# A change to a kernel

A Trainium2 kernel in raw Bass. Each change is traced through the code before it is run; then its result is given, and at the end why.

## The inputs

From the reference program:

~~~python
kernel_name = 'mk_macaron_d1_jaxref_r8_068b1b'
_drawn_inputs = setup_inputs
def setup_inputs(seed: int=0):
    np.random.seed(seed)
    _w = jnp.asarray
    def _L0_attn_setup():
        import jax, jax.numpy as jnp
        import numpy as np
        HEADS = 16
        PHI = (1.0 + np.sqrt(5.0)) / 2.0
        def phi_bias(L):
            pos = jnp.arange(L, dtype=jnp.float32) * PHI % 1.0
            dist = jnp.abs(pos[:, None] - pos[None, :])
            return jnp.log(jnp.exp(-dist) + 1e-08)
        key = jax.random.key(seed)
        k1, k2, k3, k4 = jax.random.split(key, 4)
        B, L, D = (2, 256, 128)
        x = jax.random.normal(k1, (B, L, D), dtype=jnp.float32)
        w_qkv = jax.random.normal(k2, (D, 3 * D), dtype=jnp.float32) * D ** (-0.5)
        w_proj = jax.random.normal(k3, (D, D), dtype=jnp.float32) * D ** (-0.5)
        b_proj = jax.random.normal(k4, (D,), dtype=jnp.float32) * 0.01
        return {'x': x, 'w_qkv': w_qkv, 'w_proj': w_proj, 'b_proj': b_proj}
    _L0_attn_in = _L0_attn_setup()
    def _L0_ffn_setup():
        import jax, jax.numpy as jnp
        import numpy as np
        DIM = 128
        HIDDEN = 512
        E = 8
        B, S = (2, 512)
        key = jax.random.key(seed)
        ks = jax.random.split(key, 8)
        sd = 1.0 / np.sqrt(DIM)
        sh = 1.0 / np.sqrt(HIDDEN)
        return {'x': jax.random.normal(ks[0], (B, S, DIM), dtype=jnp.float32), 'router_w': jax.random.uniform(ks[1], (DIM, E), jnp.float32, -sd, sd), 'router_b': jax.random.uniform(ks[2], (E,), jnp.float32, -sd, sd), 'w1': jax.random.uniform(ks[3], (E, DIM, 2 * HIDDEN), jnp.float32, -sd, sd), 'b1': jax.random.uniform(ks[4], (E, 2 * HIDDEN), jnp.float32, -sd, sd), 'w2': jax.random.uniform(ks[5], (E, HIDDEN, DIM), jnp.float32, -sh, sh), 'b2': jax.random.uniform(ks[6], (E, DIM), jnp.float32, -sh, sh)}
    _L0_ffn_in = _L0_ffn_setup()
    _d = {'L0_attn_x': _L0_attn_in['x'], 'L0_attn_w_qkv': _L0_attn_in['w_qkv'], 'L0_attn_w_proj': _L0_attn_in['w_proj'], 'L0_attn_b_proj': _L0_attn_in['b_proj'], 'L0_ffn_router_w': _L0_ffn_in['router_w'], 'L0_ffn_router_b': _L0_ffn_in['router_b'], 'L0_ffn_w1': _L0_ffn_in['w1'], 'L0_ffn_b1': _L0_ffn_in['b1'], 'L0_ffn_w2': _L0_ffn_in['w2'], 'L0_ffn_b2': _L0_ffn_in['b2']}
    _x0 = _d['L0_attn_x']
    _d['L0_attn_x'] = jax.random.normal(jax.random.fold_in(jax.random.key(seed), 1), (4, 1024, 128), dtype=_x0.dtype)
    del _x0
    return _d
def setup_inputs(seed=0):
    import zlib
    import numpy as np
    out = dict(_drawn_inputs(seed))
    spreads = {}
    factors = {'L0_attn_b_proj': 3.85, 'L0_ffn_b1': 3.219}
    for name, (base, spread) in spreads.items():
        noise = np.random.default_rng([zlib.crc32(name.encode()), seed]).standard_normal(out[name].shape)
        drawn = base * np.exp(spread * noise) if base else spread * noise
        out[name] = jnp.asarray(drawn.astype(out[name].dtype))
    for name, factor in factors.items():
        out[name] = (out[name] * factor).astype(out[name].dtype)
    return out
~~~

## The kernel

This version passes the check below. Parts that the changes do not touch are left out, as marked.

~~~python
from contextlib import ExitStack
import concourse.bass as bass
from concourse import mybir
P = 128
D = 128
B, L = 4, 1024
NTOK = B * L
NT = NTOK // P
HEADS, DH = 16, 8
NHEAD = B * HEADS
E, HID = 8, 512
ET = NT + E - 1
REGION = NTOK + P
SPARE = E - 1
ROW = 2 * D + 1
W1 = 2 * HID + 2 * HID // P
KT = L // P
HALF = 512
# ... lines 19 to 29 left out
SLOTSTEP = DH * DIMSTEP
BATCHSTEP = len(KSEQ) * SLOTSTEP
PBLK = L
LEAD = 3
XBUF = 4
# ... lines 35 to 37 left out
ACT = mybir.ActivationFunctionType
AX = mybir.AxisListType
F32 = mybir.dt.float32
# ... lines 41 to 47 stand in the diff
        self.nc, self.ctx = nc, ctx
    def sb(self, name, shape, dt=F32):
        return self.ctx.enter_context(self.nc.sbuf_tensor(name, shape, dt))
    def ps(self, name, shape, dt=F32):
        return self.ctx.enter_context(self.nc.psum_tensor(name, shape, dt))
    def sem(self, name):
        return self.ctx.enter_context(self.nc.semaphore(name))
def scatter_group(nc, pool, d, g, n):
    row = ROW
    for t in range(4 * n, 4 * n + 4):
        pool.indirect_dma_start(
            out=d.sorted[g.turn], out_offset=bass.IndirectOffsetOnAxis(ap=g.pos[:, t:t + 1], axis=0),
# ... lines 60 to 113 stand in the diff
        m = Mem(nc, ctx)
        def sem(name):
            return m.sem(f"s_{name}_first")
        def sb(name, shape, dt=F32):
            return m.sb(f"{name}_first", shape, dt)
# ... lines 119 to 124 left out
        s_var, s_std, s_xn, s_tp, s_xT, s_used = (
            sem(n) for n in ("var", "std", "xn", "tp", "xT", "used"))
        xn, xt = g.xn, g.xt
        s_src = [sem(f"src{n}") for n in range(groups)]
# ... lines 129 to 132 left out
        s_upto, s_rank, s_read, s_pos = sem("upto"), sem("rank"), sem("read"), sem("pos")
        plan = Plan(m, "first", psL[groups % 2])
        s_small = sem("small")
# ... lines 136 to 141 left out
        def _(sp):
            sp.dma_start(g.const[:, 0:C_DIAG], d.const[:, 0:C_DIAG]).then_inc(s_small, 16)
            sp.dma_start(g.wr[:], d.router_w).then_inc(s_small, 16)
            sp.dma_start(g.br[:], d.router_b.partition_broadcast(P)).then_inc(s_small, 16)
# ... lines 146 to 154 stand in the diff
            sp.dma_start(g.const[:, C_DIAG:], d.const[:, C_DIAG:]).then_inc(g.s_later, 16)
# ... lines 156 to 166 stand in the diff
            pool.wait_ge(g.s_put, 16 * NT)
        @block.vector
        def _(dve):
            def normalise(n):
                s = n % 2
                for j in range(4):
                    last = nc.vector.tensor_scalar(
                        xn[:, 4 * n + j, 0:D], xt[:, 4 * n + j, :],
                        mv[:, s, j, 0:1], rstd[:, s, j:j + 1], ALU.subtract, ALU.mult)
                last.then_inc(s_xn, 1)
# ... lines 177 to 240 left out
        def _(pe):
            pe.wait_ge(s_small, 3 * 16)
            def turn(n):
                s = n % 2
                pe.wait_ge(s_xn, n + 1)
                if n >= 2:
                    pe.wait_ge(s_xT, n - 1)
                for j in range(4):
                    last = nc.tensor.transpose(psT[s][:, j * D:(j + 1) * D], xn[:, 4 * n + j, 0:D], g.ident)
                last.then_inc(s_tp, 1)
            def use(n):
# ... lines 252 to 255 left out
                for j in range(4):
                    last = nc.tensor.matmul(psL[s][:, j * E:(j + 1) * E], xT[:, s, j * D:(j + 1) * D],
                                            g.wr[:], start=True, stop=True)
                last.then_inc(s_used, 1)
            def rank(n):
# ... lines 261 to 268 left out
                if n == groups - 1:
                    nc.tensor.matmul(psL[1 - s][:, 0:E], g.const[:, C_ONE:C_ONE + P], upto[:, s, :, 4],
                                     start=True, stop=True).then_inc(plan.s_cnt, 1)
# ... lines 272 to 278 left out
        def _(act):
            for t in range(-2, groups + 1):
# ... lines 281 to 284 left out
                        act.wait_ge(s_used, n - 1)
                    nc.scalar.copy(xT[:, s, :], psT[s][:]).then_inc(s_xT, 1)
                n, s = t + 2, t % 2
# ... lines 288 to 294 stand in the diff
        m = Mem(nc, ctx)
        def banks(name):
            return [m.ps(f"{name}{s}_attend", [P, HALF]) for s in range(2)]
# ... lines 298 to 304 left out
        s_src = [m.sem(f"s_src{n}_attend") for n in range(groups)]
        s_var, s_std, s_xn, s_tp, s_xT = (m.sem(f"s_{n}_attend") for n in ("var", "std", "xn", "tp", "xT"))
        s_prep, s_qk, s_vp, s_v = (m.sem(f"s_{n}_attend") for n in ("prep", "qk", "vp", "v"))
        s_hi, s_less1, s_mid, s_less2, s_lo = (
            m.sem(f"s_{n}_attend") for n in ("hi", "less1", "mid", "less2", "lo"))
# ... lines 310 to 317 left out
        def _(sp):
# ... lines 319 to 325 left out
            def store(n, z, slot, parts):
                hi = part[:, n % 2, z, 0, :]
                step = 0 if parts == "hh" else HALF
                src = bass.AP(tensor=hi.tensor, offset=hi.offset, ap=[list(hi.ap[0]), [step, len(parts)], [1, HALF]])
                to = bass.AP(tensor=d.qk.tensor,
                             offset=n // 2 * BATCHSTEP + slot * SLOTSTEP + z * L + n % 2 * HALF,
# ... lines 332 to 348 left out
        def _(dve):
# ... lines 350 to 388 left out
            def project(n, z):
                s = n % 2
                if z == 0:
                    pe.wait_ge(s_xT, n + 1)
                if n >= 2:
                    pe.wait_ge(s_lo, 2 * n - 3 + z)
                nc.tensor.matmul(psQ[z][s][:], g.wqkv[:, z * D:(z + 1) * D], xT[:, s, :],
                                 start=True, stop=True).then_inc(s_qk, 1)
# ... lines 397 to 457 left out
def phase_experts(nc, d, g, tag):
    to = d.results[tag]
    with ExitStack() as ctx:
        m = Mem(nc, ctx)
        xs = m.sb(f"xs{tag}", [P, XBUF, ROW])
        xb = m.sb(f"xb{tag}", [P, XBUF, D])
        ids = m.sb(f"ids{tag}", [P, XBUF], I32)
# ... lines 465 to 469 left out
        warm = m.sb(f"warm{tag}", [1, 1])
# ... lines 471 to 474 left out
        S = {n: m.sem(f"s_{n}{tag}") for n in
             ("xt", "xsT", "w1s", "h", "sig", "hid", "id", "yp", "y", "go")}
# ... lines 477 to 507 left out
        def _(pool):
            def step(i, r, at, q):
# ... lines 510 to 522 left out
        def _(pe):
            pe.wait_ge(g.s_w, 48)
            def step(i, r, at, q):
                s = r % 2
                if live(at, 0):
                    pe.wait_ge(S["xsT"], i + 1)
                    pe.wait_ge(S["w1s"], i + 1)
                    for a, (ps, used) in enumerate(((psG[s], "sig"), (psA[s], "hid"))):
                        if later(at, 0, 2):
                            pe.wait_ge(S[used], i - 1)
                        for c in range(4):
                            lo = (1 - a) * HID + c * P
                            last = nc.tensor.matmul(ps[:, c * P:(c + 1) * P], w1s[:, s, lo:lo + P],
# ... lines 536 to 543 left out
                if live(at, 1):
# ... lines 545 to 548 left out
                    for c in range(4):
                        last = nc.tensor.matmul(psY[1 - s][:, 0:D], hid[:, 1 - s, c * P:(c + 1) * P],
# ... lines 551 to 555 left out
        def _(dve):
            dve.wait_ge(g.s_w, 48)
            nc.vector.tensor_scalar(g.b2, g.b2, 0.5, None, ALU.mult)
            dve.drain()
            def expert(i):
                return dve.value_load(g.eid[0:1, bass.ds(i, 1)], min_val=0, max_val=E - 1)
            def step(i, r, at, q):
                s = r % 2
                if live(at, -1):
                    e = expert(i + 1)
                    if later(at, -1, 2):
                        dve.wait_ge(S["h"], 2 * i)
                        dve.wait_ge(S["hid"], i)
                    nc.vector.tensor_copy(w1s[:, 1 - s, :], g.w1[:, bass.ds(e * W1, W1)])\
                        .then_inc(S["w1s"], 1)
                    dve.wait_ge(s_xs[(r + 1) % XBUF], 16 * (q + (r + 1) // XBUF + 1))
                    if later(at, -1, XBUF):
# ... lines 573 to 580 stand in the diff
                    dve.wait_ge(S["yp"], i)
                    if later(at, 1, 2):
                        dve.wait_ge(s_st[1 - s], 16 * (2 * q + (r - 3) // 2 + 1))
                    last = nc.vector.scalar_tensor_tensor(
                        out=y[:, 1 - s, :], in0=psY[1 - s][:, 0:D], scalar=0.5, in1=more,
                        op0=ALU.mult, op1=ALU.add)
                    last.then_inc(S["y"], 1)
                if live(at, 0):
                    if later(at, 0, 2):
                        dve.wait_ge(S["yp"], i - 1)
                    for c in range(4):
                        if c == 0:
                            dve.wait_ge(S["h"], 2 * i + 2)
                            dve.wait_ge(S["sig"], i + 1)
                        last = nc.vector.scalar_tensor_tensor(
# ... lines 596 to 601 left out
        def _(act):
            nc.scalar.activation(warm[:], g.const[0:1, 0:1], ACT.Sigmoid)
            def step(i, r, at, q):
                s = r % 2
                if live(at, 0):
# ... lines 607 to 609 left out
                    for c in range(4):
                        b = 2 * HID + 4 + c
                        last = nc.scalar.activation(sig[:, s, c * P:(c + 1) * P],
# ... lines 613 to 621 left out
def load_den(sp, d, g, b):
    sums = d.sums.rearrange("(b h) e t -> b h e t", h=HEADS)
    sp.dma_start(g.den[:, b % 2, :], sums[b, :, DH, :].rearrange("h (k q) -> h k q", q=P))\
        .then_inc(g.s_den_in[b], 16)
def load_num(sp, d, g, b):
    sums = d.sums.rearrange("(b h) e t -> b h e t", h=HEADS)
    sp.dma_start(g.num[:, b % 2, :], sums[b, :, 0:DH, :]).then_inc(g.s_num_in[b], 16)
def store_rec(sp, d, g, b):
    sp.wait_ge(g.s_rec, b + 1)
    to = bass.AP(tensor=d.rec.tensor, offset=b * (HEADS * L), ap=[[P, P], [1, P]])
    sp.dma_start(to, g.rec[:, b % 2, :]).then_inc(g.s_rec_out[b], 16)
def load_rec(sp, d, g, b):
    sp.wait_ge(g.s_rec_out[b], 16)
    each = bass.AP(tensor=d.rec.tensor, offset=b * (HEADS * L), ap=[[L, HEADS], [0, DH], [1, L]])
    sp.dma_start(g.each[:, b % 2, :], each).then_inc(g.s_each[b], 16)
def load_max_parts(sp, d, g, head, batch, b):
    at = head * (2 * L) + batch * (BATCHSTEP - DIMSTEP)
# ... lines 639 to 643 left out
    at = head * (2 * L) + batch * (BATCHSTEP - DIMSTEP)
# ... lines 645 to 648 left out
def phase_attention_last(nc, d, g):
    with ExitStack() as ctx:
# ... lines 651 to 661 left out
        psE = [m.ps(f"psE{s}", [P, HALF]) for s in range(3)]
        psV = m.ps("psV", [P, HALF])
        s_mr = [m.sem(f"s_mr{n}") for n in range(NBUF)]
        s_one = m.sem("s_one")
        s_s, s_max = m.sem("s_s"), m.sem("s_max")
        s_mp, s_mt = m.sem("s_mp"), m.sem("s_mt")
        s_t, s_exp = m.sem("s_t"), m.sem("s_exp")
        s_diag, s_vst = m.sem("s_diag"), m.sem("s_vst")
        s_pv, s_ev = m.sem("s_pv"), m.sem("s_ev")
        s_os = g.s_os
        groups = NT // 4
        xn, xt = g.xn, g.xt
        aT, xT = m.sb("aT", [P, 2, HALF]), m.sb("xT_last", [P, 2, HALF])
        stats, mv = m.sb("stats_last", [P, 2, 4, 6]), m.sb("mv_last", [P, 2, 4, 2])
        var, std, rstd, less = (m.sb(f"{n}_last", [P, 2, 4]) for n in ("var", "std", "rstd", "less"))
        half_var, root = m.sb("half_var", [P, 4]), m.sb("root", [P, 4])
        bits = m.sb("bits", [P, 4], I32)
# ... lines 679 to 685 stand in the diff
        s_used, s_upto, s_rank, s_read, s_pos = (
            m.sem(f"s_{n}_last") for n in ("used", "upto", "rank", "read", "pos"))
        plan = Plan(m, "last", psL[groups % 2])
        block = ctx.enter_context(nc.Block())
        N = NHEAD
        ORDER = [0, 4, 1, 5, 2, 6, 3, 7]
        TURN = 16 * NBUF
        BANK = [n % 3 for n in range(TURN - 1)] + [1]
# ... lines 694 to 708 left out
        def is_group(n):
            return 0 <= n < groups
        def batch(q, r, head):
            return (q + (r + head) // NBUF) // (HEADS // NBUF)
# ... lines 713 to 718 stand in the diff
                    load_parts(sp, d, g, i + 2, batch(q, r, 2), (r + 2) % NBUF)
                if r % 2 == 1 and live(at, -2):
                    s = (r - 3) // 2 % 2
                    sp.wait_ge(s_ev, 2 * q + (r - 1) // 2)
                    for side in range(2):
# ... lines 724 to 729 stand in the diff
                    for u in range(4):
                        sp.dma_start(qop[b][MAX0:TROWS, :].rearrange("a (t q) -> a t q", q=P)
                                     [:, :, 32 * u:32 * u + 32],
                                     mrow[(r + 1) % 2][32 * u:32 * u + 2 * KT, :]).then_inc(s_mr[b], 16)
# ... lines 734 to 748 stand in the diff
                    store_rec(sp, d, g, 2)
                    load_rec(sp, d, g, 1)
                    sp.wait_ge(s_aT, 2)
                    load_num(sp, d, g, 2)
# ... lines 753 to 771 stand in the diff
            pe.wait_ge(s_one, 5)
            def step(i, r, at, q):
                def weigh(kt):
                    b = r % NBUF
                    for half in range(2):
                        n = 2 * kt + half
                        turn = 16 * b + n
# ... lines 779 to 781 left out
                        if later(at, 0, 1) or n >= BANK_AGE[turn]:
                            pe.wait_ge(s_exp, 16 * i + n + 1 - BANK_AGE[turn])
                        for c in range(4):
                            lo = kt * P + 32 * c
                            last = nc.tensor.matmul(psE[BANK[turn]][32 * c:32 * c + 32, :],
# ... lines 787 to 790 left out
                def score(n):
# ... lines 792 to 796 left out
                    for half in range(2):
                        lo = 32 * (u + half)
                        last = nc.tensor.matmul(psS[n % 2][:, half, :],
# ... lines 800 to 802 left out
                def gather(p):
# ... lines 804 to 811 left out
                    for k in (2 * p, 2 * p + 1):
                        for c in range(4):
                            at_c = k * PBLK + c * QUART
                            last = nc.tensor.matmul(
# ... lines 816 to 831 left out
            def project(n):
                pe.wait_ge(s_aT, n + 1)
                if n >= 1:
                    pe.wait_ge(s_x, n)
                for j in range(4):
                    last = nc.tensor.matmul(psO[:, j * D:(j + 1) * D], aT[:, n % 2, j * D:(j + 1) * D],
                                            g.wproj[:], start=True, stop=True)
                last.then_inc(s_o, 1)
            def turn(n):
                pe.wait_ge(s_xn, n + 1)
                if n >= 1:
                    pe.wait_ge(s_xT, n)
                for j in range(4):
                    last = nc.tensor.transpose(psT[:, j * D:(j + 1) * D], xn[:, 4 * n + j, 0:D], g.ident)
                last.then_inc(s_tp, 1)
            def use(n):
# ... lines 848 to 851 left out
                for j in range(4):
                    last = nc.tensor.matmul(psL[s][:, j * E:(j + 1) * E], xT[:, s, j * D:(j + 1) * D],
                                            g.wr[:], start=True, stop=True)
                last.then_inc(s_used, 1)
            def rank(n):
# ... lines 857 to 864 left out
                if n == groups - 1:
                    nc.tensor.matmul(psL[1 - s][:, 0:E], g.const[:, C_ONE:C_ONE + P], upto[:, s, :, 4],
                                     start=True, stop=True).then_inc(plan.s_cnt, 1)
            def between(at, p):
                if (at, p) == (N - 2, 0):
                    project(0)
                if (at, p) == (N - 2, 2):
                    project(1)
# ... lines 873 to 897 stand in the diff
            for s in range(2):
                nc.vector.memset(vst[s][:, :, DH:VW], 1.0).then_inc(s_one, 1)
            for s in range(2):
                nc.vector.memset(mpart[s][:, 2:4, :], 0.0).then_inc(s_one, 1)
            def step(i, r, at, q):
# ... lines 903 to 919 left out
            def reciprocals(b):
                dve.wait_ge(g.s_den_in[b], 16)
                if b >= 2:
                    dve.wait_ge(g.s_rec_out[b - 2], 16)
                nc.vector.reciprocal(g.rec[:, b % 2, :], g.den[:, b % 2, :]).then_inc(g.s_rec, 1)
            def divide(n):
# ... lines 926 to 936 stand in the diff
                    xt[:, 4 * n:4 * n + 4, :], psO.rearrange("p (j d) -> p j d", d=D),
                    xt[:, 4 * n:4 * n + 4, :], ALU.add).then_inc(s_x, 1)
            def normalise(n):
                s = n % 2
                for j in range(4):
                    last = nc.vector.tensor_scalar(
                        xn[:, 4 * n + j, 0:D], xt[:, 4 * n + j, :],
                        mv[:, s, j, 0:1], rstd[:, s, j:j + 1], ALU.subtract, ALU.mult)
                last.then_inc(s_xn, 1)
            def inverse_root(s):
                nc.vector.tensor_scalar(bits[:], var[:, s, :].bitcast(I32), 1, None, ALU.logical_shift_right)
                nc.vector.tensor_scalar(half_var[:], var[:, s, :], -0.5, None, ALU.mult)
                dve.drain()
# ... lines 950 to 966 left out
            for t in range(-2, groups + 1):
                turned, fresh, ahead = t + 1, t + 2, t + 3
# ... lines 969 to 973 left out
                if choose:
                    dve.wait_ge(s_used, t + 1)
                    nc.vector.tensor_tensor(
                        logit[:, s], psL[s][:, 0:4 * E].rearrange("p (j e) -> p j e", e=E),
                        g.br[:].unsqueeze(1).to_broadcast([P, 4, E]), ALU.add)
                dve.drain()
                if choose:
                    nc.vector.tensor_reduce(best[:, s], logit[:, s], AX.X, ALU.max)
# ... lines 982 to 987 stand in the diff
                if is_group(fresh):
                    for j in range(4):
                        nc.vector.bn_stats(stats[:, s, j, :], xt[:, 4 * fresh + j, :])
                if place:
                    dve.wait_ge(s_rank, t)
                    nc.vector.tensor_tensor(row[:, o], hot[:, o, :, 1:5].rearrange("p e j -> p j e"),
                                            psL[o][:, 4 * E:8 * E].rearrange("p (j e) -> p j e", e=E),
                                            ALU.mult).then_inc(s_read, 1)
                dve.drain()
# ... lines 997 to 1003 left out
                dve.drain()
# ... lines 1005 to 1009 left out
                if choose:
                    nc.vector.tensor_reduce(pick[:, s], eq[:, s], AX.X, ALU.min)
                    dve.drain()
                    nc.vector.tensor_tensor(hot[:, s, :, 1:5].rearrange("p e j -> p j e"), iota,
                                            pick[:, s].unsqueeze(2).to_broadcast([P, 4, E]), ALU.is_equal)
                    nc.vector.tensor_copy(hot[:, s, :, 0], upto[:, o, :, 4] if t else
                                          g.const[:, C_BASE:C_BASE + E])
                    dve.drain()
                    nc.vector.tensor_tensor_scan(
# ... lines 1019 to 1028 stand in the diff
                elif is_group(fresh):
                    dve.wait_ge(s_std, fresh + 1 - LEAD)
                    nc.vector.reciprocal(rstd[:, s, :], std[:, s, :])
                    dve.drain()
# ... lines 1033 to 1037 left out
        def _(act):
            def step(i, r, at, q):
                for n in range(16):
                    if live(at, 0):
                        act.wait_ge(s_t, 16 * i + n + 1)
                        if n == 0 and later(at, 0, 2):
                            act.wait_ge(s_pv, i - 1)
# ... lines 1045 to 1048 left out
                    if n == 0 and r % 2 == 1 and live(at, -2):
                        act.wait_ge(s_pv, i - 1)
                        s = (r - 3) // 2 % 2
                        if later(at, -3, 4):
                            act.wait_ge(s_os[s], 32 * (q + (r - 3) // 4))
# ... lines 1054 to 1061 left out
                nc.scalar.copy(xT[:, s, :], psT).then_inc(s_xT, 1)
            def between(at, p):
                if (at, p) == (N - 2, 3):
# ... lines 1065 to 1072 stand in the diff
                for j in range(4):
                    last = nc.scalar.activation(xn[:, 4 * n + j, 0:D], xt[:, 4 * n + j, :], ACT.Identity,
                                                bias=less[:, s, j:j + 1], scale=rstd[:, s, j:j + 1])
                last.then_inc(s_xn, 1)
            steps(act, step, -1, 66)
            for n in range(LEAD, groups):
                act.wait_ge(s_var, n + 1)
# ... lines 1080 to 1086 stand in the diff
            nc.gpsimd.memset(none[:], 0.0)
            x = g.xt
            nc.gpsimd.tensor_tensor(x, x, g.bproj[:].unsqueeze(1).to_broadcast([P, NT, D]), ALU.add)
            pool.drain()
            diag = g.const[:, C_DIAG:C_DIAG + KT * P].rearrange("p (k q) -> p k q", q=P)
            def step(i, r, at, q):
                if live(at, 1):
# ... lines 1094 to 1097 left out
                    if later(at, 0, 2):
                        pool.wait_ge(s_pv, i - 1)
                    nc.gpsimd.tensor_tensor(mp[:, 0, :], nm[:], none[:], ALU.add)
                    pool.drain()
                    nc.gpsimd.tensor_tensor(mp[:, 1, :], nm[:], mp[:, 0, :], ALU.subtract).then_inc(s_mp, 1)
                if live(at, 0):
                    if not live(at, 1):
                        pool.wait_ge(s_pv, i - 1)
                    nc.gpsimd.tensor_copy(
                        vst[r % 2][:, :, 0:DH].unsqueeze(1),
                        g.v[:, bass.ds(i, 1), :, :]).then_inc(s_vst, 1)
                    for h in range(2):
                        pool.wait_ge(s_exp, 16 * i + 8 * (h + 1))
                        dst = diag_blocks(prob[r % 2], h)
                        nc.gpsimd.tensor_tensor(dst, dst, diag[:, 4 * h:4 * h + 4, :],
                                                ALU.mult).then_inc(s_diag, 1)
            def diag_blocks(pr, h):
                full = pr[:, 0:P]
# ... lines 1116 to 1121 stand in the diff
            pool.wait_ge(g.s_put, 16 * NT)
class Names:
    pass
# ... lines 1125 to 1131 stand in the diff
    d.results = {"a": d.y, "b": out}
    d.sums = nc.dram_tensor("weighted_sums", (NHEAD, 32, L), F32, kind="Internal").ap()
    d.rec = nc.dram_tensor("reciprocals", (B, HEADS, L), F32, kind="Internal").ap()
    d.qk = nc.dram_tensor("qk_parts", (B, len(KSEQ), DH, HEADS, 2, L), BF16, kind="Internal").ap()
    with ExitStack() as ctx:
        m = Mem(nc, ctx)
        g.rows = m.sb("rows", [P, NT * ROW])
        g.xn = g.rows[:].rearrange("p (t r) -> p t r", r=ROW)
        g.xt = g.xn[:, :, D + 1:]
        g.const = m.sb("const", [P, C_END])
        g.ident = g.const[:, C_ID:C_ID + P]
        g.wr = m.sb("wr", [P, E])
        g.br = m.sb("br", [P, E])
# ... lines 1145 to 1154 stand in the diff
        with ExitStack() as ectx:
            em = Mem(nc, ectx)
            g.w1, g.w2 = em.sb("w1a", [P, E * W1])[:], em.sb("w2a", [P, E * HID])[:]
            g.b2 = em.sb("b2a", [P, E * D])[:]
# ... lines 1159 to 1162 left out
        with ExitStack() as actx:
            am = Mem(nc, actx)
            g.num, g.den = am.sb("num", [P, 2, L]), am.sb("den", [P, 2, P])
            g.each, g.rec = am.sb("each", [P, 2, L]), am.sb("rec", [P, 2, P])
            g.s_num_in, g.s_den_in, g.s_rec_out, g.s_each = (
                [am.sem(f"s_{n}{b}") for b in range(B)] for n in ("num_in", "den_in", "rec_out", "each"))
            g.s_rec = am.sem("s_rec")
            g.s_os = [am.sem(f"s_os{s}") for s in range(2)]
# ... lines 1171 to 1184 left out
def kernel(L0_attn_x, L0_attn_w_qkv, L0_attn_w_proj, L0_attn_b_proj, L0_ffn_router_w, L0_ffn_router_b,
# ... lines 1186 to 1201 left out
    qbias = np.zeros((6, KT, L), bf16)
    kbias = np.zeros((6 * KT + 2, L), bf16)
    for t in range(KT):
        sign = np.where(tile <= t, np.float32(1), np.float32(-1))
        for a, part in enumerate(parts(p)):
            qbias[a, t] = (sign * part.astype(np.float32)).astype(bf16)
            qbias[3 + a, t] = (-sign).astype(bf16)
            kbias[a * KT + t] = (tile == t).astype(bf16)
            kbias[(3 + a) * KT + t] = np.where(tile == t, part.astype(np.float32), np.float32(0)).astype(bf16)
    kbias[6 * KT:] = np.ones((2, L), bf16)
    const = np.zeros((P, C_END), np.float32)
# ... lines 1213 to 1218 stand in the diff
        pt = p[t * P:(t + 1) * P].astype(np.float64)
        const[:, C_DIAG + t * P:C_DIAG + (t + 1) * P] = np.exp(-2.0 * np.maximum(0.0, pt[None, :] - pt[:, None]))
    const[:, C_IOTA:C_IOTA + E] = np.arange(E) - E
    const[0, C_BASE:C_BASE + E] = np.arange(E) * REGION
# ... lines 1223 to 1228 stand in the diff
    def tiled(a):
        return np.ascontiguousarray(a.reshape(NT, P, D).transpose(1, 0, 2)).reshape(P, NT * D)
    arrays = {
        "x": tiled(np.asarray(L0_attn_x)[:, order, :]),
        "w_qkv": w_qkv, "w_proj": np.asarray(L0_attn_w_proj),
        "b_proj": np.asarray(L0_attn_b_proj),
        "router_w": np.asarray(L0_ffn_router_w), "router_b": np.asarray(L0_ffn_router_b),
        "w1": np.concatenate([np.asarray(L0_ffn_w1).transpose(1, 0, 2),
                              np.asarray(L0_ffn_b1).reshape(E, 2 * HID // P, P).transpose(2, 0, 1)],
                             axis=2).reshape(P, E * W1),
# ... lines 1239 to 1245 stand in the diff
    nc = bacc.Bacc("TRN2", target_bir_lowering=False, num_devices=1)
    ins = [nc.dram_tensor(n, a.shape, mybir.dt.from_np(a.dtype), kind="ExternalInput").ap()
           for n, a in arrays.items()]
    out = nc.dram_tensor("out_x", (NTOK, D), F32, kind="ExternalOutput").ap()
# ... lines 1250 to 1255 left out
~~~

## The check

Each version is built for the chip and then run in the instruction-level simulator with its race detector on. The run must end, and the outputs must be finite and agree with the reference within bounds. A version can fail by a data race, a semaphore race, a deadlock, NaN or inf, wrong values, a read of memory that it has not written, or a refusal by the build. The simulator fills memory that was never written with NaN and refuses most reads of bytes that still belong to an earlier tile.

## Change 1, to the kernel above

~~~diff
--- before.py
+++ after.py
@@ -41,7 +41,9 @@
 BF16 = mybir.dt.bfloat16
 I32 = mybir.dt.int32
 C_ID, C_TRI, C_ONE, C_IOTA, C_BASE, C_CARRY, C_TOK, C_TILE = 0, 128, 256, 384, 392, 400, 440, 472
-C_DIAG = C_TILE + ET
+C_BASES = C_TILE + ET
+C_PART = C_BASES + E
+C_DIAG = C_PART + 1
 C_END = C_DIAG + KT * P
 class Mem:
     def __init__(self, nc, ctx):
@@ -60,54 +62,60 @@
             in_=g.rows[:, t * row:(t + 1) * row], in_offset=None).then_inc(g.s_put, 16)
 class Plan:
     def __init__(self, m, tag, counts):
-        self.cnt, self.pad, self.end, self.step = (
-            m.sb(f"{n}_{tag}", [1, E]) for n in ("cnt", "pad", "end", "step"))
-        self.whole, self.padrow = m.sb(f"whole_{tag}", [1, E], I32), m.sb(f"padrow_{tag}", [1, E], I32)
-        self.before = m.sb(f"before_{tag}", [1, ET, E])
-        self.eidf, self.rows = m.sb(f"eidf_{tag}", [1, ET]), m.sb(f"rows_{tag}", [1, ET])
-        self.s_cnt, self.s_padrow = m.sem(f"s_cnt_{tag}"), m.sem(f"s_padrow_{tag}")
-        self.s_pad = [m.sem(f"s_pad{n}_{tag}") for n in range(2)]
+        self.cnt, self.pad, self.end, self.step, self.top, self.gap = (
+            m.sb(f"{n}_{tag}", [P, E]) for n in ("cnt", "pad", "end", "step", "top", "gap"))
+        self.whole = m.sb(f"whole_{tag}", [P, E], I32)
+        self.before, self.below = m.sb(f"before_{tag}", [P, ET, E]), m.sb(f"below_{tag}", [P, ET, E])
+        self.eidf, self.rows, self.limit = (m.sb(f"{n}_{tag}", [P, ET]) for n in ("eidf", "rows", "limit"))
+        self.s_cnt = m.sem(f"s_cnt_{tag}")
         self.counts = counts
-def plan_padding(eng, d, g, p, experts):
-    done = p.s_pad[experts[0] != 0]
-    eng.wait_ge(p.s_padrow, 1)
-    for e in experts:
-        r = eng.value_load(p.padrow[0:1, e:e + 1], min_val=e * REGION, max_val=e * REGION + NTOK)
-        eng.dma_start(d.sorted[g.turn][bass.ds(r, P), :], d.padding[e * P:(e + 1) * P, :])\
-            .then_inc(done, 16)
-    eng.wait_ge(done, 16 * len(experts))
+def fill_padding(sp, d, turn, done):
+    to = bass.AP(tensor=d.sorted[turn].tensor, offset=0, ap=[[ROW, P], [REGION * ROW, E], [1, ROW]])
+    rows = bass.AP(tensor=d.padding.tensor, offset=0, ap=[[ROW, P], [P * ROW, E], [1, ROW]])
+    sp.dma_start(to, rows).then_inc(done, 16)
+    sp.dma_start(d.sorted[turn][E * REGION:, :], d.padding[E * P:, :]).then_inc(done, 16)
 def plan_tiles(nc, dve, g, p):
-    tile_row = g.const[0:1, C_TILE:C_TILE + ET]
+    tile_row = g.const[:, C_TILE:C_TILE + ET]
     dve.wait_ge(p.s_cnt, 1)
-    nc.vector.tensor_copy(p.padrow[:], p.counts[0:1, 0:E]).then_inc(p.s_padrow, 1)
-    nc.vector.tensor_tensor(p.cnt[:], p.counts[0:1, 0:E], g.const[0:1, C_BASE:C_BASE + E], ALU.subtract)
+    nc.vector.tensor_tensor(p.cnt[:], p.counts[:, 0:E], g.const[:, C_BASES:C_BASES + E], ALU.subtract)
     dve.drain()
     nc.vector.tensor_scalar(p.pad[:], p.cnt[:], float(P - 1), None, ALU.add)
+    nc.vector.tensor_scalar(p.top[:], p.cnt[:], -float(P), 0.0, ALU.add, ALU.max)
     dve.drain()
     nc.vector.tensor_copy(p.whole[:], p.pad[:])
+    nc.vector.tensor_tensor(p.gap[:, 0:E - 1], p.top[:, 1:E], p.top[:, 0:E - 1], ALU.subtract)
+    nc.vector.tensor_scalar(p.gap[:, E - 1:E], p.top[:, E - 1:E], -1.0, None, ALU.mult)
     dve.drain()
     nc.vector.tensor_scalar(p.whole[:], p.whole[:], 7, 7, ALU.logical_shift_right,
                             ALU.logical_shift_left)
+    nc.vector.tensor_scalar(p.gap[:], p.gap[:], float(REGION), None, ALU.add)
     dve.drain()
     nc.vector.tensor_copy(p.pad[:], p.whole[:])
     dve.drain()
-    nc.vector.tensor_tensor_scan(p.end[:], g.const[0:1, C_ONE:C_ONE + E], p.pad[:], 0.0, ALU.mult, ALU.add)
+    nc.vector.tensor_tensor_scan(p.end[:], g.const[:, C_ONE:C_ONE + E], p.pad[:], 0.0, ALU.mult, ALU.add)
     nc.vector.tensor_scalar(p.step[:], p.pad[:], -1.0, float(REGION), ALU.mult, ALU.add)
     dve.drain()
-    nc.vector.tensor_tensor(p.before[:], p.end[:].unsqueeze(1).to_broadcast([1, ET, E]),
-                            tile_row.unsqueeze(2).to_broadcast([1, ET, E]), ALU.is_le)
+    nc.vector.tensor_tensor(p.before[:], p.end[:].unsqueeze(1).to_broadcast([P, ET, E]),
+                            tile_row.unsqueeze(2).to_broadcast([P, ET, E]), ALU.is_le)
     dve.drain()
     nc.vector.tensor_reduce(p.eidf[:], p.before[:], AX.X, ALU.add)
+    nc.vector.tensor_tensor(p.below[:], p.before[:], p.gap[:].unsqueeze(1).to_broadcast([P, ET, E]), ALU.mult)
     dve.drain()
-    nc.vector.tensor_tensor(p.before[:], p.before[:], p.step[:].unsqueeze(1).to_broadcast([1, ET, E]),
+    nc.vector.tensor_scalar(g.eid[:], p.eidf[0:1, :], float(E - 1), None, ALU.min)
+    nc.vector.tensor_tensor(p.before[:], p.before[:], p.step[:].unsqueeze(1).to_broadcast([P, ET, E]),
                             ALU.mult)
-    nc.vector.tensor_scalar(g.eid[:], p.eidf[:], float(E - 1), None, ALU.min)
+    nc.vector.tensor_reduce(p.limit[:], p.below[:], AX.X, ALU.add)
     dve.drain()
     nc.vector.tensor_reduce(p.rows[:], p.before[:], AX.X, ALU.add)
+    nc.vector.tensor_scalar(p.limit[:], p.limit[:], p.top[:, 0:1], None, ALU.add)
     dve.drain()
     nc.vector.tensor_tensor(p.rows[:], p.rows[:], tile_row, ALU.add)
     dve.drain()
-    nc.vector.tensor_copy(g.trow[:], p.rows[:])
+    nc.vector.tensor_tensor(g.trow[:], p.rows[0:1, :], p.limit[0:1, :], ALU.min)
+    nc.vector.tensor_tensor(p.limit[:], p.rows[:], p.limit[:], ALU.subtract)
+    dve.drain()
+    nc.vector.tensor_scalar(g.twice[:], p.limit[:], g.const[:, C_PART:C_PART + 1], float(NTOK), ALU.is_gt,
+                            ALU.mult)
 def phase_first(nc, d, g):
     groups = NT // 4
     with ExitStack() as ctx:
@@ -146,9 +154,7 @@
             for n in range(groups):
                 sp.dma_start(xt[:, 4 * n:4 * n + 4, :], d.x[:, cols(n)].rearrange("p (j d) -> p j d", d=D))\
                     .then_inc(s_src[n], 16)
-            for turn in "ab":
-                sp.dma_start(d.sorted[turn][E * REGION:, :], d.padding[E * P:, :])\
-                    .then_inc(g.s_spare, 16)
+            fill_padding(sp, d, "a", g.s_filled["a"])
             sp.dma_start(g.w1, d.w1).then_inc(g.s_w, 16)
             sp.dma_start(g.w2, d.w2).then_inc(g.s_w, 16)
             sp.dma_start(g.b2, d.b2.partition_broadcast(P)).then_inc(g.s_w, 16)
@@ -156,11 +162,10 @@
             sp.dma_start(g.wqkv[:], d.w_qkv).then_inc(g.s_later, 16)
             sp.dma_start(g.wproj[:], d.w_proj).then_inc(g.s_later, 16)
             sp.dma_start(g.bproj[:], d.b_proj.partition_broadcast(P)).then_inc(g.s_later, 16)
-            sp.wait_ge(g.s_spare, 32)
             sp.wait_ge(g.s_later, 64)
-            plan_padding(sp, d, g, plan, range(E // 2))
         @block.gpsimd
         def _(pool):
+            pool.wait_ge(g.s_filled["a"], 32)
             for t in range(groups):
                 pool.wait_ge(s_pos, t + 1)
                 scatter_group(nc, pool, d, g, t)
@@ -288,7 +293,6 @@
                 if live(n):
                     act.wait_ge(s_var, n + 1)
                     nc.scalar.activation(std[:, s, :], var[:, s, :], ACT.Sqrt).then_inc(s_std, 1)
-            plan_padding(act, d, g, plan, range(E // 2, E))
 def phase_attend(nc, d, g):
     groups = NT // 4
     with ExitStack() as ctx:
@@ -573,8 +577,9 @@
                         dve.wait_ge(s_st[1 - s], 16 * (2 * q + (r - 3) // 2 + 1))
                     nc.vector.tensor_tensor(xb[:, (r + 1) % XBUF, :], g.b2[:, bass.ds(e * D, D)],
                                             xs[:, (r + 1) % XBUF, D + 1:], ALU.add)
-                    nc.vector.tensor_copy(ids[:, (r + 1) % XBUF:(r + 1) % XBUF + 1],
-                                          xs[:, (r + 1) % XBUF, D:D + 1]).then_inc(S["id"], 1)
+                    nc.vector.tensor_tensor(ids[:, (r + 1) % XBUF:(r + 1) % XBUF + 1],
+                                            xs[:, (r + 1) % XBUF, D:D + 1],
+                                            g.twice[:, bass.ds(i + 1, 1)], ALU.max).then_inc(S["id"], 1)
                 if live(at, 1):
                     more = xb[:, (r + 3) % XBUF, :]
                     dve.drain()
@@ -679,7 +684,11 @@
         logit, eq, row = (m.sb(f"{n}_last", [P, 2, 4, E]) for n in ("logit", "eq", "row"))
         hot, upto = m.sb("hot_last", [P, 2, E, 5]), m.sb("upto_last", [P, 2, E, 5])
         best, pick, posf = (m.sb(f"{n}_last", [P, 2, 4]) for n in ("best", "pick", "posf"))
+        pickhead = g.const[:, C_DIAG:C_DIAG + KT * P]
         psO, psT = psS[0][:, 0, :], psS[0][:, 1, :]
+        psD = psE[0:2]
+        s_pick, s_spread = m.sem("s_pick"), m.sem("s_spread")
+        warm = m.sb("warm_last", [1, 1])
         psL = [psS[1][:, n, :] for n in range(2)]
         s_aT, s_o, s_x, s_var, s_std, s_rs, s_xn, s_tp, s_xT = (
             m.sem(f"s_{n}_last") for n in ("aT", "o", "x", "var", "std", "rs", "xn", "tp", "xT"))
@@ -713,6 +722,12 @@
         @block.sync
         def _(sp):
             def step(i, r, at, q):
+                if at == N - 4:
+                    for s in range(2):
+                        sp.wait_ge(s_os[s], 32 * (3 * HEADS // 4))
+                    for b in range(2):
+                        load_den(sp, d, g, b)
+                        load_num(sp, d, g, b)
                 if live(at, 2) and later(at, 0, 0):
                     if later(at, 2, NBUF):
                         sp.wait_ge(s_t, 16 * (i - 1))
@@ -724,6 +739,9 @@
                         to = bass.AP(tensor=d.sums.tensor, offset=(i - 3 + side) * (32 * L),
                                      ap=[[QUART, 4], [L, 32], [1, QUART]])
                         sp.dma_start(to, osum[s][:, side * QUART:(side + 1) * QUART]).then_inc(s_os[s], 16)
+                if at == N - 3:
+                    store_rec(sp, d, g, 0)
+                    load_den(sp, d, g, 2)
                 if live(at, 1):
                     b = (r + 1) % NBUF
                     sp.wait_ge(s_mt, i + 2)
@@ -734,15 +752,7 @@
                 if live(at, 4) and later(at, 0, 0):
                     sp.wait_ge(s_s, 8 * (i + 1))
                     load_max_parts(sp, d, g, i + 4, batch(q, r, 4), r % NBUF)
-                if at == N - 4:
-                    for s in range(2):
-                        sp.wait_ge(s_os[s], 32 * (3 * HEADS // 4))
-                    for b in range(2):
-                        load_den(sp, d, g, b)
-                        load_num(sp, d, g, b)
                 if at == N - 3:
-                    store_rec(sp, d, g, 0)
-                    load_den(sp, d, g, 2)
                     load_rec(sp, d, g, 0)
                 if at == N - 2:
                     store_rec(sp, d, g, 1)
@@ -753,19 +763,18 @@
                     load_rec(sp, d, g, 2)
             for s in range(2):
                 sp.wait_ge(g.s_out[s], 16 * STORES * (NT // 8))
+            fill_padding(sp, d, "b", g.s_filled["b"])
             steps(sp, step, -3, N + 2)
+            sp.wait_ge(s_diag, 2 * N)
+            sp.dma_start(pickhead, d.pickhead).then_inc(s_pick, 16)
             for s in range(2):
                 sp.wait_ge(s_os[s], 16 * (N // 2))
             load_den(sp, d, g, 3)
             sp.wait_ge(s_aT, 4)
             load_num(sp, d, g, 3)
-            store_rec(sp, d, g, 3)
-            load_rec(sp, d, g, 3)
-            sp.wait_ge(s_pv, N)
             sp.dma_start(g.w1, d.w1).then_inc(g.s_w, 16)
             sp.dma_start(g.w2, d.w2).then_inc(g.s_w, 16)
             sp.dma_start(g.b2, d.b2.partition_broadcast(P)).then_inc(g.s_w, 16)
-            plan_padding(sp, d, g, plan, range(E // 2))
         @block.tensor
         def _(pe):
             pe.wait_ge(s_init, 16 * 2 * NBUF)
@@ -873,25 +882,39 @@
                 if (at, p) == (N - 2, 3):
                     turn(0)
                 if (at, p) == (N - 1, 0):
+                    project(2)
                     use(0)
-                    project(2)
                 if (at, p) == (N - 1, 1):
                     turn(1)
                 if (at, p) == (N - 1, 2):
+                    project(3)
                     use(1)
                     rank(0)
-                    project(3)
-                if (at, p) == (N - 1, 3):
+                if (at, p) == (N, 1):
                     turn(2)
+            def spread(n):
+                s = n % 2
+                if n == groups - 2:
+                    pe.wait_ge(g.s_rec, B)
+                    pe.wait_ge(s_pick, 16)
+                    pe.wait_ge(s_exp, 16 * N)
+                for j in range(4):
+                    k = 4 * s + j
+                    last = nc.tensor.matmul(psD[s][:, j * P:(j + 1) * P], pickhead[:, k * P:(k + 1) * P],
+                                            g.rec[:, (B - 1) % 2, :], start=True, stop=True)
+                last.then_inc(s_spread, 1)
             steps(pe, step, -2, N + 1)
             for t in range(1, groups):
+                if is_group(t + 1) and t + 1 >= LEAD:
+                    turn(t + 1)
+                if t == 3:
+                    spread(groups - 2)
+                    spread(groups - 1)
+                if is_group(t + 3):
+                    project(t + 3)
                 if is_group(t + 1):
-                    if t + 1 >= LEAD:
-                        turn(t + 1)
                     use(t + 1)
                 rank(t)
-                if is_group(t + 3):
-                    project(t + 3)
         @block.vector
         def _(dve):
             nc.vector.memset(psV[:], 0.0).then_inc(s_one, 1)
@@ -926,11 +949,15 @@
                 b, c = n // 2, slice(n % 2 * HALF, (n % 2 + 1) * HALF)
                 if n % 2 == 0:
                     dve.wait_ge(g.s_num_in[b], 16)
-                    dve.wait_ge(g.s_each[b], 16)
                 if n >= 2:
                     dve.wait_ge(s_o, n - 1)
-                nc.vector.tensor_tensor(aT[:, n % 2, :], g.num[:, b % 2, c], g.each[:, b % 2, c],
-                                        ALU.mult).then_inc(s_aT, 1)
+                if b < B - 1:
+                    dve.wait_ge(g.s_each[b], 16)
+                    each = g.each[:, b % 2, c]
+                else:
+                    dve.wait_ge(s_spread, n % 2 + 1)
+                    each = psD[n % 2][:]
+                nc.vector.tensor_tensor(aT[:, n % 2, :], g.num[:, b % 2, c], each, ALU.mult).then_inc(s_aT, 1)
             def new_x(n):
                 dve.wait_ge(s_o, n + 1)
                 nc.vector.tensor_tensor(
@@ -982,6 +1009,8 @@
                 if is_group(fresh):
                     new_x(fresh)
                 dve.drain()
+                if is_group(ahead):
+                    divide(ahead)
                 if choose:
                     nc.vector.tensor_tensor(eq[:, s], logit[:, s],
                                             best[:, s].unsqueeze(2).to_broadcast([P, 4, E]), ALU.is_equal)
@@ -1019,10 +1048,8 @@
                         upto[:, s].rearrange("p e j -> p (e j)"), g.const[:, C_CARRY:C_CARRY + 5 * E],
                         hot[:, s].rearrange("p e j -> p (e j)"), 0.0, ALU.mult, ALU.add)\
                         .then_inc(s_upto, 1)
-                if ahead == 6:
-                    reciprocals(3)
-                if is_group(ahead):
-                    divide(ahead)
+                if ahead == groups - 3:
+                    reciprocals(B - 1)
                 if is_group(fresh) and fresh < LEAD:
                     dve.drain()
                     inverse_root(s)
@@ -1065,8 +1092,9 @@
                     turned(0)
                 if (at, p) == (N - 1, 1):
                     turned(1)
-                if (at, p) == (N - 1, 3):
+                if (at, p) == (N, 3):
                     turned(2)
+                    nc.scalar.activation(warm[:], g.const[0:1, 0:1], ACT.Sqrt)
             def normalise(n):
                 s = n % 2
                 act.wait_ge(s_rs, n + 1 - LEAD)
@@ -1080,7 +1108,6 @@
                 nc.scalar.activation(std[:, n % 2, :], var[:, n % 2, :], ACT.Sqrt).then_inc(s_std, 1)
                 normalise(n)
                 turned(n)
-            plan_padding(act, d, g, plan, range(E // 2, E))
         @block.gpsimd
         def _(pool):
             pool.wait_ge(s_one, 5)
@@ -1116,6 +1143,7 @@
                 return bass.AP(tensor=full.tensor, offset=full.offset + 4 * h * (PBLK + P),
                                ap=[list(full.ap[0]), [PBLK + P, 4], [1, P]])
             steps(pool, step, -1, 64)
+            pool.wait_ge(g.s_filled["b"], 32)
             for t in range(groups):
                 pool.wait_ge(s_pos, t + 1)
                 scatter_group(nc, pool, d, g, t)
@@ -1125,7 +1153,7 @@
 def build(nc, ins, out):
     d, g = Names(), Names()
     d.x, d.w_qkv, d.w_proj, d.b_proj, d.router_w, d.router_b = ins[0:6]
-    d.w1, d.w2, d.b2, d.const, d.padding, d.qbias, d.kbias = ins[6:13]
+    d.w1, d.w2, d.b2, d.const, d.padding, d.pickhead, d.qbias, d.kbias = ins[6:14]
     d.sorted = {turn: nc.dram_tensor(f"sorted_{turn}", (E * REGION + SPARE * P, ROW), F32,
                                      kind="Internal").ap() for turn in "ab"}
     d.y = nc.dram_tensor("results", (NTOK, D), F32, kind="Internal").ap()
@@ -1145,10 +1173,12 @@
         g.wqkv = m.sb("wqkv", [P, 3 * D])
         g.wproj = m.sb("wproj", [P, D])
         g.bproj = m.sb("bproj", [P, D])
-        g.s_spare, g.s_later = m.sem("s_spare"), m.sem("s_later")
+        g.s_later = m.sem("s_later")
+        g.s_filled = {turn: m.sem(f"s_filled_{turn}") for turn in "ab"}
         g.pos = m.sb("pos", [P, NT], I32)
         g.eid = m.sb("eid", [1, ET], I32)
         g.trow = m.sb("trow", [1, ET], I32)
+        g.twice = m.sb("twice", [P, ET])
         def experts(tag):
             g.s_w, g.s_put = m.sem(f"s_w{tag}"), m.sem(f"s_put{tag}")
             g.turn = tag
@@ -1213,6 +1243,10 @@
     const[:, C_ID:C_ID + P] = np.eye(P)
     const[:, C_TRI:C_TRI + P] = np.triu(np.ones((P, P)), 1)
     const[:, C_ONE:C_ONE + P] = 1.0
+    pickhead = np.zeros((HEADS, KT, KT, HEADS, DH), np.float32)
+    for h in range(HEADS):
+        for k in range(KT):
+            pickhead[h, k, k, h] = 1.0
     padding = np.zeros(((E + SPARE) * P, ROW), np.float32)
     padding[:, D] = NTOK + np.arange((E + SPARE) * P)
     for t in range(KT):
@@ -1223,6 +1257,8 @@
     const[:, C_CARRY:C_CARRY + 5 * E] = np.tile([0.0, 1.0, 1.0, 1.0, 1.0], E)
     const[:, C_TOK:C_TOK + NT] = np.arange(P)[:, None] * NT + np.arange(NT)
     const[:, C_TILE:C_TILE + ET] = np.arange(ET) * P
+    const[:, C_BASES:C_BASES + E] = np.arange(E) * REGION
+    const[:, C_PART] = np.arange(P)
     w_qkv = np.asarray(L0_attn_w_qkv).copy()
     by_dim = w_qkv[:, :2 * D].reshape(D, 2, HEADS, DH).transpose(0, 1, 3, 2)
     w_qkv[:, :2 * D] = by_dim.reshape(D, 2 * D)
@@ -1239,7 +1275,7 @@
         "w2": np.ascontiguousarray(np.asarray(L0_ffn_w2).reshape(E, HID // P, P, D).transpose(2, 0, 1, 3))
                 .reshape(P, E * HID),
         "b2": np.asarray(L0_ffn_b2).reshape(E * D),
-        "const": const, "padding": padding,
+        "const": const, "padding": padding, "pickhead": pickhead.reshape(P, KT * P),
         "qbias": qbias.reshape(6 * KT, L), "kbias": kbias,
     }
     arrays = {f"in_{n}": np.ascontiguousarray(a) for n, a in arrays.items()}
~~~

### Trace

1. Hunks in order.
- Constants: `C_BASES`, `C_PART` are inserted and `C_DIAG` moves by 9 columns.
- `Plan` and `plan_tiles`: tiles go from one partition to P, with `top`, `gap`, `below`, `limit`; `s_padrow` and `s_pad` go; `g.twice` is written.
- `fill_padding` replaces `plan_padding`; `g.s_filled` replaces `g.s_spare`.
- Experts: `ids` is a max with `g.twice`.
- Attention: `psD = psE[0:2]`, `s_pick`, `s_spread`, `warm`. sync loads move, `pickhead` loads over the diagonal constants, and batch 3's reciprocal round trip and `sp.wait_ge(s_pv, N)` go.
- PE: `project`, `use`, `turn(2)` are reordered and `spread` is added. DVE: `divide` and `reciprocals` move. ACT: `turned(2)` moves.
- Pool waits on `s_filled`. Build and host: `pickhead`, new constants.

2. Constants. C_TILE=472, ET=39, so C_BASES=511, C_PART=519, C_DIAG=520. The first load covers `0:C_DIAG`, so both new fields arrive under `s_small`. The host writes both on all partitions.

3. Are the counts valid on every partition? The last `rank` uses `g.const[:, C_ONE:C_ONE + P]`, a 128x128 block of ones, so every output partition holds the column sum. The base is on partition 0 only (`const[0, C_BASE...]`), so the sum is base plus count everywhere; subtracting `C_BASES` is right. n=7 has s=1 and writes psL[0]; `psL[groups % 2]` is psL[0].

4. Plan arithmetic. `top` is max(cnt-128, 0). `gap[e]` is REGION+top[e+1]-top[e], and `gap[7]` is REGION-top[7]. Adding `top[:, 0:1]` telescopes to e*REGION+top[e]; with all eight before, 8*REGION. Take cnt=300 for e=0: pad 384, tiles at 0, 128, 256, limit 172. `trow` is 0, 128, 172. For the third, rows-limit=84, and `is_gt` against the partition marks p<84, rows 172 to 255, exactly those tile two already did. For cnt=50: pad 128, limit 0, row 0, nothing marked. cnt=0 gives no tile. A surplus tile k rows of tiles past the end has rows=8*REGION+128k, `trow` 8*REGION; k=0 reads spare padding, k>=1 marks everything. All values are exact in fp32.

5. Drains in that chain. `whole` and `gap` are each written one drain after their source; `below` reads `before` one drain after it, and `before` is overwritten only after the next drain. Closing pair: `g.trow` reads `p.limit`, then `tensor_tensor(p.limit[:], p.rows[:], p.limit[:]...)` overwrites it without a drain. Is that a hazard? It is write-after-read on DVE, a strict FIFO, and the Trainium skill's VectorE page describes the next op as not starting until the pipe empties, warning instead about read-after-write. Its own read-after-write of `limit` has a drain. A small doubt stays on how the detector treats it.

6. `fill_padding`. Destination rows are e*4224+p, source rows e*128+p, with 257 contiguous elements each; the second DMA covers 7*128 rows on both sides. The ranges are disjoint. Both count to 32, and the pool waits 32 before any scatter to the same tensor, for a and for b. If cnt<128, rows cnt..127 keep padding; if cnt>=128 no tile reaches past cnt. So every row read is written, and the removed tail padding is not needed.

7. Experts. `g.twice[:, bass.ds(i + 1, 1)]` is [P,1] fp32, index 0 at i=-1 and 38 at i=37. A max of id and 4096 gives an out-of-range id, the same class as `padding[:, D] = NTOK + ...`; the store's bounds line is left out. Padding ids above 4096 survive. `twice` is written in the previous block on DVE.

8. sync before and within the steps. At N-4 the waits are s_os>=384; 24 pairs, 12 per slot, were issued by step 49, and step 60 is even and issues no store, so the move changes nothing there. At N-3 `store_rec(0)` waits s_rec>=1 ahead of the DMA for head 62's `mrow`. Could DVE need that row before `reciprocals(0)`? PE's `project(0)` at (N-2,0) already needs divide(0), so the reciprocal must come early; its position is in lines left out.

9. `pickhead`. It overwrites the diagonals after `s_diag >= 2*N` = 128, the pool's two increments for each of 64 heads, so the last reader is done. Size 1024 columns both sides. Row h*8+k has ones at columns k*128+h*8+d. `g.rec` has partition h*8+k, 128 tokens. The product puts rec[(h,k),q] on partition h*8+d, the layout of `g.num`. Halves: s=0 takes k=0..3, s=1 takes k=4..7.

10. `psD` reuse. `pe.wait_ge(s_exp, 16 * N)` = 1024 means all exps have read psE. fp32 operands, 128 columns each, one bank per s. `divide(6)` waits s_spread>=1 and reads bank 0 while spread(7) writes bank 1. One PSUM input on the DVE instruction is legal.

11. Batch 3 buffers. `load_den(3)` reuses slot 1 after store_rec(1) saw s_rec>=2; num slot 1 after s_aT>=4 (divide 3). `reciprocals(3)` waits `s_rec_out[1]`. What did the removed `s_pv` wait protect? The s_os waits for 512 include the last pair's store, which follows s_ev, which follows ACT's s_pv wait, so it is still implied. The allocation of g.w1 is left out.

12. Deadlock trace, tail. PE t=1: project(4), use(2), rank(1). t=2: turn(3), project(5), use(3), rank(2). t=3: turn(4), spread(6), spread(7), project(6), use(4). DVE t=2: s_used>=3, new_x(4) (project 4), divide(5), place on rank(1), scan, reciprocals(3), then std of group 4. That std needs ACT past turned(3), hence turn(3), first in PE t=2. DVE t=3: use(3), new_x(5) from project(5), divide(6) waits spread(6), which needs s_rec=4 from DVE t=2, s_pick and turn(4), whose xn follows DVE t=2. No cycle. t=4: divide(7) waits s_spread>=2 and s_o>=6, project(6), satisfied.

13. Deadlock trace, head. DVE t=0: normalise(1), use(0), new_x(2) from project(2) at (N-1,0), divide(3), scan; normalise(2) opens t=1. PE (N-1,2): project(3), use(1), rank(0) need nothing of DVE later than that scan. The evacuation of the last pair follows in ACT's step 65. The calls of `between` are left out.

14. Space: growth is about 1.7 KiB, mostly `below`; the total cannot be formed.

15. Weighing: the arithmetic of overlapping tiles, the semaphore totals and the reordered waits all close. The riskiest new access is spread into psE with `pickhead` over the diagonals, closed by `pe.wait_ge(s_exp, 16 * N)` and `sp.wait_ge(s_diag, 2 * N)`. Remaining doubt is the early `store_rec(0)` and unseen allocations. A pass is forecast.

Verdict before the run: it passes the check (chance of passing: 80 in 100).

### Result

The version failed with a data race.

~~~text
RaceCondition: Single-core race (core 0)
WRITE(limit_first) without proper synchronization with prior op READ(limit_first) which is DVE instruction #222, but this WRITE is only synchronized with DVE instructions through #221.
Prior Instruction I-517 : DVE TensorTensor out=[dt.int32@trow_set:[[39, 1], [1, 39]]] in=[dt.float32@rows_first_set:[[39, 1], [1, 39]], dt.float32@limit_first_set:[[39, 1], [1, 39]]] op=AluOpType.min 
Current Instruction I-518 : DVE TensorTensor out=[dt.float32@limit_first_set:[[39, 128], [1, 39]]] in=[dt.float32@rows_first_set:[[39, 128], [1, 39]], dt.float32@limit_first_set:[[39, 128], [1, 39]]] op=AluOpType.subtract 
~~~

## Trying a fix

Step 5 named this pair but argued it safe. I-517, which is DVE #222, reads `limit_first` for `g.trow`; I-518 overwrites it, synchronized only through #221, the point that the preceding drain covers. A `dve.drain()` between the two must supply #222. No other printed pair in `plan_tiles` has this same slip.

~~~diff
--- before.py
+++ after.py
@@ -113,4 +113,5 @@
     dve.drain()
     nc.vector.tensor_tensor(g.trow[:], p.rows[0:1, :], p.limit[0:1, :], ALU.min)
+    dve.drain()
     nc.vector.tensor_tensor(p.limit[:], p.rows[:], p.limit[:], ALU.subtract)
     dve.drain()
~~~

The added drain orders the read of `p.limit` by `g.trow` before the subtraction that writes it, and `plan_tiles` serves both phases, so `limit_last` is covered too. It adds no storage and changes no semaphore count or value. The first failure came early, so the reordered waits, the reuse of `psE` by `spread` and the unseen allocation of `g.w1` after the removed `s_pv` wait could still hide a second fault. Chance of passing: 82 in 100.

The patched version passed the check.

The run confirms that the added `dve.drain()` removes the reported race and that no second fault showed behind it; the patched version was not run on a chip. It cures the reported fault and keeps all of the change. By the printed code, writing the difference to `p.eidf`, whose last read is already drained, and reading it there would also do; that form was not run.

## Why change 1 failed

The deciding rule comes from the message: the race detector does not take DVE program order as ordering a write after a read, so a drain or wait has to stand between. Before the change nothing in `plan_tiles` overwrote the tile that `g.trow` was made from after that read: `nc.vector.tensor_copy(g.trow[:], p.rows[:])` was the last instruction of `plan_tiles`.

On a chip, harm is doubtful. The skill calls the engine's queue strict FIFO, and its VectorE page says the next op waits for the pipe to empty, but adds that an op not held starts earlier. Its measured hazards are reads after writes; it does not measure this write after a read. The page's start-to-start ordering and the message therefore differ, and the chip outcome stays unclear (not run).

The trace in hindsight. Step 5 went wrong. It closed the pair on "a strict FIFO" and the pipe emptying, and so assumed that queue order satisfies the race detector, though the check runs with that detector on. It noted "a small doubt" on the detector, then step 15 dropped it and ranked other places as the remaining doubt.

The printed code pointed the other way: the old `plan_tiles` put a `dve.drain()` between the `tensor_reduce` that reads `p.before` and the product that overwrites `p.before` in place, and the undrained neighbour of that product, the write of `g.eid`, touched different buffers. The new pair was the only one in the chain where one instruction reads a buffer and the undrained next one overwrites it.

Step 12 has a slip that changes nothing in its conclusion: `divide(7)` waits for `s_o` to reach 6, which `project(5)` already gives, not `project(6)`. The pass of the patched version shows that the doubt of step 8 was harmless in this check: the early `store_rec(0)` brought no deadlock.

To carry over. When a DVE chain gains an instruction that overwrites a buffer, in place or not, check that a `dve.drain()` or wait separates it from every earlier DVE instruction that reads the buffer; this check's detector does not accept queue order for write-after-read.
